# A change to a kernel

A Trainium2 kernel in raw Bass. Each change is traced through the code before it is run; then its result is given, and at the end why.

## The inputs

From the reference program:

~~~python
kernel_name = 'mk_xattn_ffn_d1_seqx_r2_27e98e'
~~~

The reference program's inputs, by name, type and shape:

~~~text
x: float32 [1, 4096, 512]
ctx_1024: float32 [1, 3202, 512]
L0_xattn_Wq: float32 [512, 512]
L0_xattn_bq: float32 [512]
L0_xattn_Wk: float32 [512, 512]
L0_xattn_bk: float32 [512]
L0_xattn_Wv: float32 [512, 512]
L0_xattn_bv: float32 [512]
L0_xattn_Wo: float32 [512, 512]
L0_xattn_bo: float32 [512]
L0_ffn_W_experts: float32 [8, 512, 512]
L0_ffn_b_experts: float32 [8, 512]
L0_ffn_W_router: float32 [8, 512]
L0_ffn_b_router: float32 [8]
~~~

## The kernel

This version passes the check below. Parts that the changes do not touch are left out, as marked.

~~~python
from contextlib import ExitStack
import concourse.bass as bass
from concourse import mybir
F32 = mybir.dt.float32
F32R = mybir.dt.float32r
U32 = mybir.dt.uint32
ROW = 516
RSTD_AT, SHIFT_AT, MIX_AT = 512, 513, 514
I32 = mybir.dt.int32
ALU = mybir.AluOpType
ACT = mybir.ActivationFunctionType
AX = mybir.AxisListType
ds = bass.ds
P = 128
CH = 512
EPS = 1e-5
HEADS, DH = 16, 32
HG = P // DH
WIDEST = 30.0
# ... lines 20 to 29 stand in the diff
WO_ITS, WO_LOW_AT, BO_IT = (4, 5, 6, 7), 9, 9
FIRST_HIGH_TILE, FIRST_LOW_AT = 20, 15
AHEAD_TILES = 2
SHIFT_PART = 2
TERMS = ((0, 0), (0, 1), (1, 0))
PIECE_ENDS = (1, 4, 7, 10, 13, 16, 19, 22)
def build_program(nc, x, ctxT, Wq, bq, Wk, bk, Wv, bv, Wo, bo, WeT, be, WrT, br, out):
    L, D = x.shape
    S = ctxT.shape[1]
    KT = D // P
    NG = HEADS // HG
    NC = L // CH
    NSC = -(-S // CH)
    NT = -(-S // P)
    SP_ = NT * P
    LAST = S - (NT - 1) * P
    NE = br.shape[0]
    SCALE = float(DH) ** -0.5
    TPC = CH // P
# ... lines 49 to 52 left out
    v_d = dram("v_scratch", [P, NT, D], F32)
# ... lines 54 to 59 left out
    with ctx:
# ... lines 61 to 64 left out
        psum = ctx.enter_context(nc.psum_tensor("psum", [P, 8, CH], F32))
# ... lines 66 to 69 left out
        q_st = [until_slots.enter_context(nc.sbuf_tensor("q_st0", [P, HG, CH], F32R, side="right"))]
# ... lines 71 to 83 left out
        o_stored = sem("o_stored")
        shared_rows = sb("shared_rows", [P, 4, CH], F32)
        last = last_results(sb, sem, dram, shared_rows, o_d, o_stored)
        q_st.append(until_slots.enter_context(nc.sbuf_tensor("q_st1", [P, HG, CH], F32R, side="right")))
# ... lines 88 to 94 left out
def projections(nc, mem, sb0, sem, psum, ident, ident_ready, unbounded, g):
    L, D, S, KT, NG, NC, NSC, NT, LAST, TPC = (g[n] for n in "L D S KT NG NC NSC NT LAST TPC".split())
    x, ctxT, kh_d, kl_d, v_d, qh_d, ql_d, SCALE = (g[n] for n in "x ctxT kh_d kl_d v_d qh_d ql_d SCALE".split())
    last_w = S - (NSC - 1) * CH
    with mem:
# ... lines 100 to 123 left out
        q_norms = sb("q_norms", [P, NC], F32)
# ... lines 125 to 188 left out
        with nc.Block() as block:
            @block.sync
            def _(sp):
# ... lines 192 to 203 left out
                sp.dma_start(bv_all[:], g["bv"].rearrange("(o n) -> o n", o=1).to_broadcast([P, D])).then_inc(bias_in, 16)
# ... lines 205 to 208 left out
                def store_kv(c, b, w):
# ... lines 210 to 216 left out
                    else:
# ... lines 218 to 220 left out
                        sp.dma_start(v_d[0:LAST, ds(c * TPC + full, 1), :], v_sb[b][0:LAST, full:full + 1, :]).then_inc(v_stored[b], 16)
# ... lines 222 to 251 left out
                for js in (range(half), range(half, NG)):
                    sp.wait_ge(q_hi, (NC - 1) * NG + js.stop)
                    sp.wait_ge(q_lo, (NC - 1) * NG + js.stop)
                    for dst, made in ((qh_d, o_hi), (ql_d, o_lo)):
                        sp.dma_start(dst[:, js.start:js.stop, ds((NC - 1) * CH, CH)],
                                     made[(NC - 1) % 2][:, js.start:js.stop, :].bitcast(F32)).then_inc(q_stored[(NC - 1) % 2], 16)
                sp.wait_ge(q_stored[0], 32)
                load_queries(sp, g, 0, 0, g["q_in"][0])
                for b in range(2):
                    sp.wait_ge(k_stored[b], 32 * ((NSC + 1 - b) // 2))
                    sp.wait_ge(v_stored[b], 16 * ((NSC + 1 - b) // 2 + (1 - b)))
                    sp.wait_ge(q_stored[b], 32 * (NC // 2 + b))
            @block.gpsimd
            def _(pool):
# ... lines 266 to 269 left out
                def square(c, b, w, hi, squared, summed):
                    for j in range(NG):
# ... lines 272 to 275 left out
                        pool.tensor_tensor(squares[:, j, 0:w], h, h, ALU.mult).then_inc(squared, 1)
# ... lines 277 to 291 left out
            def _(act):
# ... lines 293 to 310 left out
                act.activation(w_hi[2][:], w_raw[2][:], ACT.Copy).then_inc(w_hi_ready, 1)
# ... lines 312 to 325 left out
                def x_split(c, b):
                    for k in range(KT):
                        act.wait_ge(x_turned, c * KT + (k + 1))
                        act.activation(a_hi[b][:, k, :], psum[:, k, :], ACT.Copy).then_inc(x_hi, 1)
# ... lines 330 to 351 left out
            def _(dve):
# ... lines 353 to 383 left out
                for j in range(NG):
                    for h in range(HG):
                        dve.memset(of_head[h * DH:(h + 1) * DH, j, HG * j + h:HG * j + h + 1].bitcast(F32), 1.0).then_inc(selector, 1)
# ... lines 387 to 398 left out
                def ln(c, b, i):
                    base = c * LN_STEPS
                    n = [0]
                    def step(ins, wait=True):
                        n[0] += 1
                        ins.then_inc(ln_step, 1)
                        if wait:
                            dve.wait_ge(ln_step, base + n[0])
# ... lines 407 to 422 left out
                    for t in range(TPC):
                        ins = dve.tensor_scalar(xn[b][:, t, :], xn[b][:, t, :], mv[:, t, 0:1], rstd[:, t:t + 1],
                                                ALU.subtract, ALU.mult)
# ... lines 426 to 453 left out
                q_search(NC - 1)
                dve.wait_ge(k_searched, NSC)
                dve.wait_ge(q_searched, NC)
# ... lines 457 to 459 left out
                dve.tensor_tensor(norms[:], k_norm[:], q_norm[:], ALU.mult).then_inc(fold, 1)
# ... lines 461 to 465 left out
                dve.tensor_scalar(too_wide[:], too_wide[:], -1.0, 1.0, ALU.mult, ALU.add).then_inc(fold, 1)
# ... lines 467 to 470 left out
            def _(pe):
                def products(bank, m, n, lhs, rhs):
                    terms = [(k, a, b) for k in range(KT) for a, b in ((0, 0), (0, 1), (1, 0))]
                    for q, (k, a, b) in enumerate(terms):
                        mm = pe.matmul(psum[0:m, bank, 0:n], lhs[a](k), rhs[b](k), start=q == 0, stop=q == len(terms) - 1)
                    return mm
                def sum_squares(c, bank, w, squared, summed):
                    pe.wait_ge(squared, (c + 1) * NG)
                    for j in range(NG):
                        mm = pe.matmul(psum[:, bank, 0:w], of_head[:, j, :], squares[:, j, 0:w], start=j == 0, stop=j == NG - 1)
                    mm.then_inc(summed, 1)
# ... lines 482 to 497 left out
                for k in range(KT):
# ... lines 499 to 505 left out
                    for j in range(NG):
                        terms = ((w_hi, a_hi), (w_hi, a_lo), (w_lo, a_hi))
                        for n, (W, A) in enumerate(terms):
                            mm = pe.matmul(psum[:, j, :], W[0][:, k, j * P:(j + 1) * P], A[0][:, k, :],
                                           start=k == 0 and n == 0, stop=last and n == len(terms) - 1)
                        if last:
                            mm.then_inc(k_mm, 1)
# ... lines 513 to 524 left out
                def turn(c, b):
                    pe.wait_ge(xn_ready, c + 1)
                    pe.wait_ge(x_lo, c * KT)
                    for k in range(KT):
                        if k == Q_SUM_BANK and not (isinstance(c, int) and c < 2):
                            pe.wait_ge(q_searched, c - 1)
                        for t in range(TPC):
                            mm = pe.transpose(psum[:, k, t * P:(t + 1) * P], xn[b][:, t, k * P:(k + 1) * P], ident[:])
                        mm.then_inc(x_turned, 1)
# ... lines 534 to 554 left out
                    q_products(c, b, range(half, NG))
                q_chunks(pe, q_chunk)
                pe.wait_ge(q_searched, NC - 1)
                sum_squares(NC - 1, Q_SUM_BANK, CH, q_squared, q_summed)
# ... lines 559 to 565 stand in the diff
    sums_ready = sem("sums_ready")
    sums_copied = sem("sums_copied")
    bounced = sem("bounced")
    sums_spread = sem("sums_spread")
    inverted = sem("inverted")
    inv_in = sem("inv_in")
    o_left = sem("o_left")
    o_final = sem("o_final")
    return locals()
def load_queries(sp, g, b, it, count):
    for part, src in enumerate((g["qh_d"], g["ql_d"])):
        sp.dma_start(g["q_st"][b][:, part, :].bitcast(F32), src.rearrange("p j l -> p (j l)")[:, ds(it * CH, CH)]).then_inc(count, 16)
def load_shift(sp, g, b, it, count):
    sp.dma_start(g["q_st"][b][0:P:DH, SHIFT_PART, :].bitcast(F32),
# ... lines 580 to 587 left out
def split_attended_high(act, g, i):
# ... lines 589 to 591 left out
    act.activation(attended_parts(g["q_st"], i)[0], attended(g["q_st"], i // 2)[:, :, i % 2, :].bitcast(F32), ACT.Copy).then_inc(g["attended_high"], 1)
# ... lines 593 to 596 left out
def project_rows(pe, psum, g, i, bank):
# ... lines 598 to 603 left out
    for t, (j, A, W) in enumerate(terms):
        mm = pe.matmul(psum[:, bank, :], A[:, j, :], W[:, j, :], start=False, stop=t == len(terms) - 1)
    mm.then_inc(g["wo_mm"], 1)
def store_result(eng, a, j, c):
    place = a["o_d"].rearrange("n (a d) k r -> n d a k r", d=DH)
    b, k = c % 2, c // 2
    for h in range(HG):
        eng.dma_start(place[ds(j * HG + h, 1), :, 2 * b:2 * b + 2, ds(k, 1), :].rearrange("o d a x r -> (o d) a (x r)"),
# ... lines 612 to 618 stand in the diff
    pool.wait_ge(a["inverted"], it + 1)
# ... lines 620 to 626 stand in the diff
def normalise(dve, a, it):
# ... lines 628 to 634 stand in the diff
    NIT = NG * NC
    NT = NT - 1
    REST = HG * LAST
    REST_ROWS = 2 * DH + REST
    STEPS = NT + 1
    FILLS = 7 + HG
    ident = g["ident"]
    O_BANK, LAST_SUM_BANK = ATTENDED_BANK, FIRST_BANK
    results = g["last"]
    TPC = CH // P
    STORES = HG * 16
    with mem:
# ... lines 647 to 651 left out
        v_st = sb("v_st", [P, NT, P], F32)
        ones = sb("ones", [P, DH], F32)
        one_raw = sb("one_raw", [P, D], F32)
        rest_k_raw = sb("rest_k_raw", [P, NG, 2, LAST], F32)
        rest_k = sb("rest_k", [P, NG, 2, 3 * DH], F32R)
        rest_shift = sb("rest_shift", [P, 3 * DH], F32R)
        rest_v = sb("rest_v", [REST_ROWS, NG, P], F32R)
        rest_raw = sb("rest_raw", [REST_ROWS, NG, P], F32)
        rest_probs = sb("rest_probs", [REST_ROWS, CH], F32)
        rest_split = sb("rest_split", [REST_ROWS, CH], F32R)
        probs = sb("probs", [P, P_RING, HG, CH], F32)
# ... lines 663 to 665 left out
        recip, o_sb = (results[n] for n in "recip o_sb".split())
# ... lines 667 to 669 left out
        cuts = [0, *PIECE_ENDS, NT]
        pieces = [(a, b - a) for a, b in zip(cuts, cuts[1:])]
        K_PIECES = len(pieces)
        piece_of = {a: n for n, (a, _) in enumerate(pieces)}
# ... lines 674 to 696 left out
        pv_done = sem("pv_done")
        added = sem("added")
        sums_ready, sums_copied, o_final, o_left = (results[n] for n in "sums_ready sums_copied o_final o_left".split())
        small_in, wo_in, wo_hi_ready, wo_lo_ready, o_stored = (
            g[n] for n in "small_in wo_in wo_hi_ready wo_lo_ready o_stored".split())
        wo_hi, wo_lo, wr, bo_pair, br_all = (g[n] for n in "wo_hi wo_lo wr bo_pair br_all".split())
        bo_high_ready, rest_in = g["bo_high_ready"], g["rest_in"]
        def load_k(sp, j, first, n, count):
            for part, src in enumerate((kh_d, kl_d)):
                sp.dma_start(k_st[:, part:part + 1, first:first + n].bitcast(F32), src[:, ds(j, 1), first:first + n]).then_inc(count, 16)
# ... lines 707 to 720 stand in the diff
            return rests_piled(it) + 16 * i if i else rests_piled(it) - 16 * HG
        summed = [t for t in range(NT) if t not in PILED]
        tile_adds = len(summed) - 2
        adds = tile_adds + 2
        def p_slot(it, t):
            return (it * NT + t) % P_RING
# ... lines 727 to 738 left out
        with nc.Block() as block:
            @block.gpsimd
            def _(pool):
                pool.memset(bo_pair[:, D:].bitcast(F32), 0.0).then_inc(picks_filled, 1)
                pool.wait_ge(picks_filled, 1)
                for r in (0, DH):
                    pool.memset(bo_pair[r:r + 1, D:].bitcast(F32), 1.0).then_inc(picks_filled, 1)
                pool.wait_ge(picks_filled, 3)
# ... lines 747 to 753 stand in the diff
                                       rest_split[DH:DH + REST, :].bitcast(F32), ALU.subtract).then_inc(rest_ready, 1)
                    pool.wait_ge(rest_ready, it + 1)
                def pile_first(it):
                    t = PILED[0]
                    pool.wait_ge(exp_done, it * STEPS + place(t) + 1)
                    if it > 0:
                        pool.wait_ge(added, it * adds)
                    pool.dma_start(out=pile[:], in_=probs[:, p_slot(it, t)]).then_inc(piled, 16)
                    pool.wait_ge(piled, tile_piled(it, 0))
                    for h in range(HG):
                        rows = slice(h * LAST, (h + 1) * LAST)
                        pool.dma_start(out=pile[rows, h, :], in_=rest_probs[rows, :], accum_op=ALU.add).then_inc(piled, 16)
                def pile_up(it, i):
                    t = PILED[i]
                    pool.wait_ge(exp_done, it * STEPS + place(t) + 1)
# ... lines 769 to 783 stand in the diff
                        pool.wait_ge(bo_high_ready, 2)
            @block.sync
            def _(sp):
                def queries(it, b, shifted):
# ... lines 788 to 790 left out
                def keys(j, before, n, shifted):
                    a, m = pieces[n]
                    if before is not None:
                        sp.wait_ge(s_ready, before * STEPS + place(a + m - 1) + 1)
                    sp.wait_ge(k_in[n % 2], 32 * (key_arrivals(j, n, shifted) - 1))
                    load_k(sp, j, a * P, piece_end(n) - a * P, k_in[n % 2])
                def values(j, before, n):
                    a, m = pieces[n]
                    if before is not None:
                        sp.wait_ge(pv_done, before * NT + (a + m))
                    sp.wait_ge(v_in[n % 2], 16 * (arrivals(j, n) - 1))
                    sp.dma_start(v_st[:, a:a + m, :], v_d[:, a:a + m, ds(j * P, P)]).then_inc(v_in[n % 2], 16)
                def result(it):
                    j, c = divmod(it, NC)
                    sp.wait_ge(o_final, it + 1)
                    store_result(sp, results, j, c)
# ... lines 807 to 810 left out
                def step(it, shifted):
                    j, c = divmod(it, NC)
                    reload = c == NC - 1 and j + 1 < NG
                    if reload:
# ... lines 815 to 822 stand in the diff
                            sp.wait_ge(wo_lo_ready, n)
                        if n < NG:
                            sp.dma_start(one_raw[:], g["Wo"][n * P:(n + 1) * P, :]).then_inc(wo_in, 16)
                        else:
                            sp.dma_start(one_raw[:], g["bo"].rearrange("(o n) -> o n", o=1).to_broadcast([P, D])).then_inc(small_in, 16)
                    if FILL_FROM <= it < FILL_FROM + FILL_ITS:
                        fill_table(it - FILL_FROM)
                    if reload:
                        keys(j + 1, it, K_PIECES - 1, shifted)
                    if it + 2 < NIT:
                        sp.wait_ge(s_ready, (it + 1) * STEPS)
                        queries(it + 2, it % 2, shifted)
                    if reload:
                        values(j + 1, it, K_PIECES - 1)
                def weighted(shifted):
# ... lines 838 to 840 left out
                    for n in range(2, K_PIECES):
                        keys(0, None, n, shifted)
                        values(0, None, n)
                        if n == REST_AFTER:
                            sp.wait_ge(filled, FILLS)
                            for o in (0, DH, 2 * DH):
                                for h in range(HG):
                                    sp.dma_start(rest_raw[o + h * LAST:o + (h + 1) * LAST, :, h * DH:(h + 1) * DH],
                                                 v_d[0:LAST, NT, :].rearrange("p (j x) -> p j x", j=NG)[:, :, h * DH:(h + 1) * DH]).then_inc(rest_in, 16)
                    queries(1, 1, shifted)
                    sp.dma_start(wr[:], g["WrT"].rearrange("(k p) e -> p k e", p=P)).then_inc(small_in, 16)
                    sp.dma_start(br_all[:], g["br"].rearrange("(o n) -> o n", o=1).to_broadcast(list(br_all.shape))).then_inc(small_in, 16)
                    for it in range(NIT - 1):
                        step(it, shifted)
                    sp.wait_ge(s_ready, (NIT - 1) * STEPS)
                    load_attended(sp, g, 0)
                    step(NIT - 1, shifted)
                load_k(sp, 0, 0, piece_end(0), first_k_in)
                load_k(sp, 0, piece_end(0), piece_end(1) - piece_end(0), k_in[1])
                sp.dma_start(v_st[:, 0:pieces[0][1], :], v_d[:, 0:pieces[0][1], 0:P]).then_inc(first_v_in, 16)
                values(0, None, 1)
                for part, src in enumerate((kh_d, kl_d)):
                    sp.dma_start(rest_k_raw[:, :, part, :], src[:, :, S - LAST:S]).then_inc(rest_k_in, 16)
                with sp.If(sp.value_load(unbounded[0:1, 0:1], min_val=0, max_val=1) == 1):
# ... lines 865 to 867 left out
                    with sp.Fori(0, NG) as j:
                        sp.wait_ge(ma_mm, j * (NC * TPC * HG * 2))
                        load_k(sp, j, 0, S, ma_k_in)
                        with sp.Fori(0, NC) as c:
                            sp.wait_ge(ma_mm, j * (NC * TPC * HG * 2) + c * (TPC * HG * 2))
                            load_queries(sp, g, 0, j * NC + c, ma_q_in)
                            sp.wait_ge(ma_neg, j * NC + c + 1)
# ... lines 875 to 877 left out
                    sp.wait_ge(ma_stored, NIT * HG * 16)
# ... lines 879 to 884 left out
                sp.wait_ge(s_ready, NIT * STEPS)
                load_attended(sp, g, 1)
                sp.wait_ge(o_stored, (NIT - 1) * STORES)
                sp.wait_ge(g["table_filled"], 32 * FILL_ITS)
            @block.scalar
            def _(act):
                act.preload_act_table(ACT.Exp)
                def fetch(it):
                    act.wait_ge(pv_done, (it + 1) * NT)
                    if it > 1:
                        act.wait_ge(o_stored, (it - 1) * STORES)
# ... lines 896 to 904 stand in the diff
                        act.wait_ge(rest_ready, it)
                        act.wait_ge(piled, rests_piled(it - 1))
                    act.activation(rest_probs[:], psum[0:REST_ROWS, rest_bank(it), :], ACT.Exp, bias=-WIDEST, scale=SCALE).then_inc(exp_done, 1)
                def step(it):
                    for t in range(NT):
                        if t == REST_TILE:
# ... lines 911 to 922 stand in the diff
                            act.wait_ge(rest_in, 16 * 3 * HG)
                            act.activation(rest_v[:], rest_raw[:], ACT.Copy).then_inc(rest_v_stage, 1)
                        if it == BO_IT and t == BO_TILE:
                            act.wait_ge(small_in, 48)
                            act.activation(bo_pair[:, 0:D], one_raw[:], ACT.Copy).then_inc(bo_high_ready, 1)
                        act.wait_ge(s_ready, it * STEPS + place(t) + 1)
                        if it * NT + t >= P_RING:
                            was, u = divmod(it * NT + t - P_RING, NT)
                            act.wait_ge(pv_done, was * NT + u + 1)
                            if u in PILED:
                                act.wait_ge(piled, tile_piled(was, PILED.index(u)))
                            else:
                                act.wait_ge(added, was * adds + add_of(u) + 1)
                        p = p_slot(it, t)
                        act.activation(probs[:, p, 0, :], psum[:, FIRST_BANK, :], ACT.Exp, bias=-WIDEST, scale=SCALE).then_inc(first_done, 1)
                        act.activation(probs[:, p, 1:HG, :], psum[:, bank(it, t, 1):bank(it, t, 1) + HG - 1, :], ACT.Exp, bias=-WIDEST, scale=SCALE).then_inc(exp_done, 1)
                for it in range(NIT):
                    step(it)
                split_attended_high(act, g, 1)
                fetch(NIT - 1)
            @block.vector
            def _(dve):
# ... lines 945 to 952 left out
                for h in range(HG):
                    dve.memset(rest_shift[h * DH:h * DH + 1, :].rearrange("p (o x) -> p o x", x=DH)[:, :, h * LAST:(h + 1) * LAST].bitcast(F32), 1.0).then_inc(filled, 1)
                dve.wait_ge(filled, FILLS)
                with dve.If(dve.value_load(unbounded[0:1, 0:1], min_val=0, max_val=1) == 1):
                    with dve.Fori(0, NIT) as it:
# ... lines 958 to 971 left out
                        dve.tensor_scalar(neg[:], mxx[:], -1.0, None, ALU.mult).then_inc(ma_neg, 1)
                def rest_places(h):
                    return rest_k[h * DH:(h + 1) * DH].rearrange("p j a (o x) -> p (j a) o x", x=DH)[:, :, :, h * LAST:(h + 1) * LAST]
                def build_rest_keys():
                    dve.wait_ge(rest_k_in, 32)
                    for h in range(HG):
                        dve.tensor_copy(rest_places(h), rest_k_raw[h * DH:(h + 1) * DH].rearrange("p j a x -> p (j a) x").unsqueeze(2)
                                        .to_broadcast([DH, NG * 2, 3, LAST])).then_inc(rest_k_built, 1)
                def add(it, k):
                    t = summed[k + 2]
                    into = odd_sums if k % 2 else even_sums[it % 2]
                    dve.wait_ge(exp_done, it * STEPS + place(t) + 1)
# ... lines 984 to 989 left out
                    a = probs[:, p_slot(it, summed[k])] if k < 2 else into[:]
                    nc.vector.tensor_tensor(into[:], a, probs[:, p_slot(it, t)], ALU.add).then_inc(added, 1)
# ... lines 992 to 997 left out
                    nc.vector.tensor_tensor(total[:], total[:], pile[:], ALU.add).then_inc(added, 1)
                def step(it):
                    for k in range(tile_adds):
                        if k == REST_V_AT and it == 0:
# ... lines 1002 to 1012 stand in the diff
                            dve.tensor_tensor(wo_lo[:, n], one_raw[:], wo_hi[:, n].bitcast(F32), ALU.subtract).then_inc(wo_lo_ready, 1)
                        if k == FIRST_LOW_AT and it == NIT - 1:
                            split_attended_low(dve, g, 0)
                    merge(it)
                build_rest_keys()
                for it in range(NIT):
# ... lines 1019 to 1021 left out
            def _(pe):
                def products(it, t, h, term, start, stop):
                    part, of = TERMS[term]
                    rows = slice(h * DH, (h + 1) * DH)
                    return nc.tensor.matmul(psum[:, bank(it, t, h), :], k_st[rows, part, t * P:(t + 1) * P], q_st[it % 2][rows, of, :], start=start, stop=stop)
                def scores(it, t, shifted):
                    if t == 0:
                        pe.wait_ge(q_in[it % 2], queries_in(it, shifted))
                    if it + t == 0:
# ... lines 1031 to 1037 stand in the diff
                    for term in range(len(TERMS)):
                        last = term == len(TERMS) - 1 and not shifted
                        for h in range(HG):
                            mm = products(it, t, h, term, term == 0, last)
                    if shifted:
                        for h in range(HG):
                            row = slice(h * DH, h * DH + 1)
                            mm = nc.tensor.matmul(psum[:, bank(it, t, h), :], shift_ones[row, :], q_st[it % 2][row, SHIFT_PART, :], start=False, stop=True)
                    mm.then_inc(s_ready, 1)
                def rest_scores(it, shifted):
                    b, j = it % 2, it // NC
                    pe.wait_ge(exp_done, it * STEPS + place(REST_TILE - 2) + 1)
# ... lines 1050 to 1052 left out
                    for term, (part, of) in enumerate(TERMS):
                        mm = nc.tensor.matmul(psum[0:REST_ROWS, rest_bank(it), :], rest_k[:, j, part, 0:REST_ROWS], q_st[b][:, of, :],
                                              start=term == 0, stop=term == len(TERMS) - 1 and not shifted)
                    if shifted:
                        mm = nc.tensor.matmul(psum[0:REST_ROWS, rest_bank(it), :], rest_shift[:, 0:REST_ROWS], q_st[b][:, SHIFT_PART, :], start=False, stop=True)
                    mm.then_inc(s_ready, 1)
                def weigh_rest(it):
# ... lines 1060 to 1066 stand in the diff
                    return mm
                def weigh(it, t):
                    if it + t == 0:
                        pe.wait_ge(first_v_in, 16)
                    elif t in piece_of:
                        n = piece_of[t]
                        pe.wait_ge(v_in[n % 2], 16 * arrivals(it // NC, n))
                    pe.wait_ge(exp_done, it * STEPS + place(t) + 1)
# ... lines 1075 to 1082 stand in the diff
                def ahead(it, t, shifted):
                    if t >= NT:
# ... lines 1085 to 1092 stand in the diff
                def step(it, shifted):
                    for t in range(NT):
                        if it == 0 and t == 0:
# ... lines 1096 to 1104 stand in the diff
                            it = j * NC + c
                            pe.wait_ge(ma_k_in, (j + 1) * 32)
                            pe.wait_ge(ma_q_in, (it + 1) * 32)
                            k = 0
                            for t in range(TPC):
                                for h in range(HG):
                                    rows = slice(h * DH, (h + 1) * DH)
                                    for half in range(2):
# ... lines 1113 to 1117 left out
                                        for b in range(4 * half, min(4 * half + 4, -(-S // CH))):
                                            w = min(CH, S - b * CH)
                                            for term, (part, of) in enumerate(TERMS):
                                                mm = pe.matmul(psum[:, b, 0:w], q_st[0][rows, of, t * P:(t + 1) * P],
                                                               k_st[rows, part, b * CH:b * CH + w], start=term == 0, stop=term == len(TERMS) - 1)
                                        mm.then_inc(ma_mm, 1)
                    pe.wait_ge(ma_q_in, (NIT * 2 + 3) * 16)
                    pe.wait_ge(filled, FILLS)
                    for it in range(NIT):
                        step(it, True)
                with pe.Else():
                    for it in range(NIT):
# ... lines 1130 to 1132 left out
                pe.wait_ge(exp_done, NIT * STEPS)
                project_rows(pe, psum, g, 0, 0)
                sum_probs(NIT - 1)
def routed_experts(nc, sb, sem, psum, ident, g):
    L, D, KT, NE = (g[n] for n in "L D KT NE".split())
    NTL = L // P
    K = 2
# ... lines 1140 to 1144 left out
    before = sb("picked_before", [P, NTL + 1, K, NE], F32R)
# ... lines 1146 to 1159 left out
def route_tokens(nc, mem, sb0, sem, psum, ident, g, h):
    D, KT, NG, NE = (g[n] for n in "D KT NG NE".split())
    x, WeT, wr, br_all = (g[n] for n in "x WeT wr br_all".split())
    small_in, results, psum_sums = g["small_in"], g["last"], psum[:, 7, :]
    LAST = (HEADS // HG) * (g["L"] // CH) - 1
    STORES = HG * 16
    NTL, K, table, we_hi, we_lo, picked, before, mix = (h[n] for n in "NTL K table we_hi we_lo picked before mix".split())
# ... lines 1167 to 1169 left out
    NGR = NTL // G4
    TURN = 2
    ROUTE, SHARE, SCALE, CHOOSE, COUNT, EXPS, WEIGHTS = 6, 7, 5, 8, 10, 10, 11
    STEPS = (NGR - 1) * G4 + WEIGHTS + 1
    WO_BANKS, T_BANK, PART_BANK, R_BANK = 4, 4, 6, 7
# ... lines 1175 to 1177 left out
    with mem:
# ... lines 1179 to 1183 left out
        turned_rows = g["shared_rows"]
        parts = sb("parts", [P, G4 * P], F32)
        wr_wide = sb("wr_wide", [P, KT, DH], F32)
# ... lines 1187 to 1231 left out
        with nc.Block() as block:
# ... lines 1233 to 1275 left out
            def _(act):
                def split_high(n):
                    k, e = piece(n)
                    act.wait_ge(we_in[n % RING], 16 * (n // RING + 1))
                    act.activation(we_hi[:, k, e, :], we_raw[n % RING][:], ACT.Copy).then_inc(we_hi_ready, 1)
# ... lines 1281 to 1285 left out
                def copy_turned(i):
# ... lines 1287 to 1290 left out
                    act.activation(turned_rows[:, :, u * P:(u + 1) * P], psum[:, T_BANK + i % 2, :].rearrange("p (k n) -> p k n", k=KT),
                                   ACT.Copy).then_inc(copied, 1)
                def copy_parts(q):
# ... lines 1294 to 1296 left out
                    act.activation(parts[:], psum[:, PART_BANK, :], ACT.Copy).then_inc(parts_copied, 1)
# ... lines 1298 to 1304 left out
                act.wait_ge(results["o_final"], LAST + 1)
                store_result(act, results, HEADS // HG - 1, LAST % (g["L"] // CH))
                for i in range(STEPS):
# ... lines 1308 to 1311 left out
                    if i == TURN:
                        act.wait_ge(results["o_stored"], (LAST + 1) * STORES)
# ... lines 1314 to 1328 left out
            def _(dve):
                n = h["chained"]
                def step(ins):
                    n[0] += 1
                    ins.then_inc(chain, 1)
                    dve.wait_ge(chain, n[0])
# ... lines 1335 to 1353 left out
                def scale(q):
                    dve.wait_ge(rstd_ready, q + 1)
                    step(dve.tensor_tensor(tmp[:], rstd[:], rstd[:], ALU.mult))
                    step(dve.tensor_tensor(tmp[:], tmp[:], var[:], ALU.mult))
                    step(dve.tensor_scalar(tmp[:], tmp[:], -0.5, 1.5, ALU.mult, ALU.add))
                    step(dve.tensor_tensor(rows[q % 2][:, :, RSTD_AT], rstd[:], tmp[:], ALU.mult))
                    dve.scalar_tensor_tensor(out=rows[q % 2][:, :, SHIFT_AT], in0=mv[:, :, 0], scalar=-1.0, in1=rows[q % 2][:, :, RSTD_AT],
                                             op0=ALU.mult, op1=ALU.mult).then_inc(rows_ready, 1)
                def choose(q):
                    r = rows[q % 2]
                    dve.wait_ge(rows_ready, q + 1)
                    step(dve.tensor_tensor(of_shift[:], r[:, :, SHIFT_AT:SHIFT_AT + 1].to_broadcast([P, G4, NE]),
                                           wr_sums[:].unsqueeze(1).to_broadcast([P, G4, NE]), ALU.mult))
                    step(dve.tensor_tensor(of_shift[:], of_shift[:], br_all[:].unsqueeze(1).to_broadcast([P, G4, NE]), ALU.add))
                    dve.wait_ge(routed, 1 + q + 1)
                    step(dve.tensor_tensor(logits[:], psum[:, R_BANK, 0:G4 * NE].rearrange("p (u e) -> p u e", u=G4),
                                           r[:, :, RSTD_AT:RSTD_AT + 1].to_broadcast([P, G4, NE]), ALU.mult))
# ... lines 1371 to 1376 left out
                    dve.tensor_tensor(below[:], top[:], top[:, :, 0:1].to_broadcast([P, G4, 8]), ALU.subtract).then_inc(below_ready, 1)
                def count(q):
# ... lines 1379 to 1384 left out
                    step(dve.tensor_tensor(picked[:, q * G4:(q + 1) * G4], number[:].unsqueeze(1).unsqueeze(1).to_broadcast([P, G4, K, NE]),
                                           at[:].unsqueeze(3).to_broadcast([P, G4, K, NE]), ALU.is_equal))
                    for u in range(q * G4, (q + 1) * G4):
                        step(dve.tensor_tensor(before[:, u + 1], before[:, u].bitcast(F32), picked[:, u].bitcast(F32), ALU.add))
                def weights(q):
                    dve.wait_ge(ex_ready, q + 1)
                    step(dve.tensor_reduce(total[:], below[:], AX.X, ALU.add))
                    step(dve.reciprocal(total[:], total[:]))
                    dve.tensor_tensor(mix[:, q * G4:(q + 1) * G4, :], below[:, :, 0:K], total[:].unsqueeze(2).to_broadcast([P, G4, K]),
                                      ALU.mult).then_inc(mix_ready, 1)
                def beside(i):
# ... lines 1396 to 1400 left out
                    if i == 1:
# ... lines 1402 to 1404 left out
                        step(dve.tensor_scalar(before[:, 0], lane[:, 0:K * NE].rearrange("p (k e) -> p k e", k=K), 0.0, None, ALU.mult))
                    if i == 2:
                        step(dve.tensor_tensor(fold[:], ident[:, 0:NE], ident[:, DH:DH + NE], ALU.add))
                        for k in range(2, KT):
                            ins = dve.tensor_tensor(fold[:], fold[:], ident[:, k * DH:k * DH + NE], ALU.add)
                            if k == KT - 1:
                                ins.then_inc(router_ready, 1)
                            else:
                                step(ins)
                    if i == 3:
                        dve.wait_ge(routed, 1)
# ... lines 1416 to 1425 stand in the diff
                            split_attended_low(dve, g, i + 2)
                        residual(i)
                        beside(i)
                        if i % 2:
# ... lines 1430 to 1441 left out
            def _(pe):
# ... lines 1443 to 1446 left out
                def turn(i):
# ... lines 1448 to 1451 left out
                    for k in range(KT):
                        mm = pe.transpose(psum[:, T_BANK + i % 2, k * P:(k + 1) * P], rows[q % 2][:, u, k * P:(k + 1) * P], ident[:])
                    mm.then_inc(turned, 1)
                def route(q):
# ... lines 1456 to 1460 left out
                    for k in range(KT):
                        mm = pe.matmul(psum[k * DH:(k + 1) * DH, PART_BANK, :], wr_wide[:, k, :], turned_rows[:, k, :], start=True, stop=True)
                    mm.then_inc(parted, 1)
                def share(q):
# ... lines 1465 to 1467 left out
                    for u in range(G4):
                        mm = pe.matmul(psum[:, R_BANK, u * NE:(u + 1) * NE], parts[:, u * P:(u + 1) * P], fold[:], start=True, stop=True)
                    mm.then_inc(routed, 1)
                pe.wait_ge(small_in, 48)
                for i in range(STEPS):
                    if 0 < i < NTL:
                        project(i)
                    if i == 2:
                        pe.wait_ge(router_ready, 2)
                        pe.wait_ge(results["o_final"], LAST + 1)
                        for k in range(KT):
                            mm = pe.matmul(psum[:, R_BANK, 0:NE], all_one, wr[:, k, :], start=k == 0, stop=k == KT - 1)
                        mm.then_inc(routed, 1)
# ... lines 1481 to 1486 left out
def mix_experts(nc, mem, sb0, sem, psum, ident, g, h):
    D, KT, NE, L, out = (g[n] for n in "D KT NE L out".split())
    NTL, K, NS, table, we_hi, we_lo, picked, before, mix = (h[n] for n in "NTL K NS table we_hi we_lo picked before mix".split())
# ... lines 1490 to 1492 left out
    NGR = NTL // G4
# ... lines 1494 to 1497 left out
    RANK_BANK, COUNT_BANK, PLACE_BANK, T_BANK = 0, 1, 2, 4
    OUT_BANKS = (6, 7, 0, 1)
# ... lines 1500 to 1503 left out
    with mem:
# ... lines 1505 to 1527 left out
        rows_flat = g["shared_rows"][:].rearrange("p n c -> p (n c)")
        xs = [rows_flat[:, b * D:(b + 1) * D] for b in range(2)]
        place = xs[0].rearrange("p (i k e) -> p i k e", k=K, e=NE)
# ... lines 1531 to 1556 left out
        with nc.Block(no_gpsimd_drain=True) as block:
            @block.sync
            def _(sp):
                for e in range(NE):
                    sp.dma_start(be_all[:, e, :], g["be"][e:e + 1, :].to_broadcast([P, D])).then_inc(be_in, 16)
# ... lines 1562 to 1614 left out
            def _(act):
# ... lines 1616 to 1622 left out
                def high(s):
# ... lines 1624 to 1626 left out
                    act.activation(x_hi[s % 2], psum[:, T_BANK + s % 2, :].rearrange("p (k n) -> p k n", k=KT), ACT.Copy).then_inc(xh_done, 1)
                act.wait_ge(counted, 4)
                for b in range(HOLD):
                    act.activation(hold[b][:, 0:ROW].rearrange("p (u n) -> p u n", u=G4),
                                   h["lane_wide"][:].unsqueeze(1).to_broadcast([P, G4, P + 1]), ACT.Copy, scale=0.0).then_inc(counted, 1)
# ... lines 1632 to 1641 left out
            def _(dve):
                c = h["chained"]
                def step(ins):
                    c[0] += 1
                    ins.then_inc(chain, 1)
                    dve.wait_ge(chain, c[0])
                def mark_tiles(k, q):
# ... lines 1649 to 1652 left out
                    dve.tensor_tensor(at_tile[m % 2], lane[:, 0:NSE].unsqueeze(1).to_broadcast([P, G4, NSE]),
                                      tile_of[:, us, k:k + 1].to_broadcast([P, G4, NSE]), ALU.is_equal).then_inc(marked, 1)
# ... lines 1655 to 1660 left out
                def index(k):
# ... lines 1662 to 1667 left out
                    dve.tensor_scalar(near[k][:], row_of[:], 2.0, None, ALU.mult).then_inc(indexed, 1)
# ... lines 1669 to 1746 left out
            def _(pe):
# ... lines 1748 to 1754 left out
                def turn(s):
# ... lines 1756 to 1758 left out
                    for k in range(KT):
                        mm = pe.transpose(psum[:, T_BANK + s % 2, k * P:(k + 1) * P], xs[s % 2][:, k * P:(k + 1) * P], ident[:])
# ... lines 1761 to 1764 left out
                def multiply(s, e):
# ... lines 1766 to 1770 left out
                    for t, (k, A, W) in enumerate(terms):
                        mm = pe.matmul(psum[:, OUT_BANKS[s % 4], :], A[s % 2][:, k, :], W[:, k, ds(e, 1), :].rearrange("p o n -> p (o n)"),
# ... lines 1773 to 1815 left out
~~~

## The check

Each version is built for the chip and then run in the instruction-level simulator with its race detector on. The run must end, and the outputs must be finite and agree with the reference within bounds. A version can fail by a data race, a semaphore race, a deadlock, NaN or inf, wrong values, a read of memory that it has not written, or a refusal by the build. The simulator fills memory that was never written with NaN and refuses most reads of bytes that still belong to an earlier tile. The race detector takes semaphore waits and drains, with what follows from them, as order. Queue order serves between TensorE's matmuls and transposes, except in the row-tile case below; on another engine it does not order a compute instruction's write after an earlier compute instruction's read, whatever the distance. It also counts as data races, when nothing orders them, two engines on one PSUM bank and 32-partition quadrant, reads included; two matmuls from different row tiles of one tiling mode into one bank and quadrant; and two Pool instructions in which different Q7 cores both read or both write the same 16 partitions, the cores being counted from each operand's start partition. A wait on an engine's compute instruction covers its earlier compute instructions. Most reads of SBUF or PSUM bytes last written under another tensor's name are refused, padding included.

## Change 1, to the kernel above

~~~diff
--- before.py
+++ after.py
@@ -20,10 +20,10 @@
 SLACK = 1.02
 P_RING = 9
 FIRST_BANK, SETS, ATTENDED_BANK = 7, (0, 3), 6
-REST_TILE, SUM_TILE = 2, 5
+REST_TILE, CATCH_UP_TILES = 2, (12, 5)
 PILED = (4, 9, 14, 19)
-REST_V_AT, REST_AT = 13, 21
-INVERT_AT, NORMALISE_AT = 7, 12
+REST_V_AT = 13
+INVERT_AT, NORMALISE_AT, LATE_INVERT_AT, LATE_NORMALISE_AT = 7, 12, 14, 18
 REST_AFTER = 5
 FILL_FROM, FILL_ITS = 9, 8
 REST_V_TILE, BO_TILE = 16, 8
@@ -559,7 +559,7 @@
                 pe.wait_ge(fold, 3)
                 pe.transpose(psum[0:1, K_SUM_BANK, 0:P], norms[:], ident[:]).then_inc(norms_turned, 1)
 def last_results(sb, sem, dram, shared_rows, o_d, o_stored):
-    recip, o_sb = shared_rows[:, 0, :], [shared_rows[:, 1 + b, :] for b in range(2)]
+    recip, o_sb = [shared_rows[:, 3 * b, :] for b in range(2)], [shared_rows[:, 1 + b, :] for b in range(2)]
     spread = sb("spread", [P, CH // DH], F32)
     spread_inv = sb("spread_inv", [P, CH // DH], F32)
     sum_d, inv_d = (dram(name, [HG, CH], F32) for name in ("sum_scratch", "inv_scratch"))
@@ -612,7 +612,7 @@
                       a["o_sb"][c % 2][h * DH:(h + 1) * DH, :].rearrange("p (a r) -> p a r", a=2)).then_inc(a["o_stored"], 16)
 def spread_sums(pool, a, it):
     pool.wait_ge(a["sums_copied"], it + 1)
-    pool.dma_start(a["sum_d"], a["recip"][0:P:DH, :]).then_inc(a["bounced"], 16)
+    pool.dma_start(a["sum_d"], a["recip"][it % 2][0:P:DH, :]).then_inc(a["bounced"], 16)
     pool.wait_ge(a["bounced"], it * 32 + 16)
     pool.dma_start(a["spread"][:], a["sum_d"].rearrange("h (p f) -> (h p) f", p=DH)).then_inc(a["sums_spread"], 16)
 def broadcast_inverses(pool, a, it):
@@ -620,7 +620,7 @@
     pool.dma_start(a["inv_d"].rearrange("h (p f) -> (h p) f", p=DH), a["spread_inv"][:]).then_inc(a["bounced"], 16)
     pool.wait_ge(a["bounced"], it * 32 + 32)
     for h in range(HG):
-        pool.dma_start(a["recip"][h * DH:(h + 1) * DH, :], a["inv_d"][h:h + 1, :].to_broadcast([DH, CH])).then_inc(a["inv_in"], 16)
+        pool.dma_start(a["recip"][it % 2][h * DH:(h + 1) * DH, :], a["inv_d"][h:h + 1, :].to_broadcast([DH, CH])).then_inc(a["inv_in"], 16)
 def invert_sums(dve, a, it):
     dve.wait_ge(a["sums_spread"], it * 16 + 16)
     dve.reciprocal(a["spread_inv"][:], a["spread"][:]).then_inc(a["inverted"], 1)
@@ -628,7 +628,7 @@
     dve.wait_ge(a["inv_in"], it * (16 * HG) + 16 * HG)
     dve.wait_ge(a["o_left"], it + 1)
     o = a["o_sb"][it % 2]
-    dve.tensor_tensor(o, o, a["recip"], ALU.mult).then_inc(a["o_final"], 1)
+    dve.tensor_tensor(o, o, a["recip"][it % 2], ALU.mult).then_inc(a["o_final"], 1)
 def attention(nc, mem, sb0, sem, psum, unbounded, g):
     S, SP_, NG, NC, NT, LAST, SCALE, D, L = (g[n] for n in "S SP_ NG NC NT LAST SCALE D L".split())
     kh_d, kl_d, v_d, qh_d, ql_d, shift_d = (g[n] for n in "kh_d kl_d v_d qh_d ql_d shift_d".split())
@@ -707,14 +707,22 @@
         assert LAST == 2
         def place(t):
             return t + (t >= REST_TILE)
+        catch_up = {NIT - 2: CATCH_UP_TILES[0], NIT - 1: CATCH_UP_TILES[1]}
+        assert REST_TILE < min(CATCH_UP_TILES)
+        def summed_in(it):
+            return ([it - 2] if 2 <= it < NIT - 1 else []) + ([it - 1] if it in catch_up else [])
         def fills_before(it, t):
-            return it * (STEPS + 1) + place(t) + (t >= SUM_TILE)
+            return it * STEPS + (it == NIT - 1) + place(t) + (it in catch_up and t >= catch_up[it])
         def bank(it, t, h):
             return SETS[fills_before(it, t) % 2] + h - 1 if h else FIRST_BANK
         def rest_bank(it):
             return SETS[(fills_before(it, REST_TILE) - 1) % 2]
         def sum_bank(it):
-            return SETS[(fills_before(it + 1, SUM_TILE) - 1) % 2] if it + 1 < NIT else LAST_SUM_BANK
+            if it == NIT - 1:
+                return LAST_SUM_BANK
+            if it + 1 in catch_up:
+                return SETS[(fills_before(it + 1, catch_up[it + 1]) - 1) % 2]
+            return rest_bank(it + 2) + 1
         def rests_piled(it):
             return 16 * (it * (len(PILED) + HG) + 1 + HG)
         def tile_piled(it, i):
@@ -747,7 +755,7 @@
                 def split_rest(it):
                     pool.wait_ge(exp_done, it * STEPS + REST_TILE + 1)
                     if it > 0:
-                        pool.wait_ge(pv_done, (it - 1) * NT + REST_AT + 1)
+                        pool.wait_ge(pv_done, it * NT)
                     pool.tensor_copy(rest_split[:], rest_probs[:]).then_inc(rest_high, 1)
                     pool.wait_ge(rest_high, it + 1)
                     pool.tensor_tensor(rest_split[DH:DH + REST, :], rest_probs[DH:DH + REST, :],
@@ -769,15 +777,20 @@
                     pool.wait_ge(piled, tile_piled(it, i - 1) if i > 1 else rests_piled(it))
                     pool.dma_start(out=pile[:], in_=probs[:, p_slot(it, t)], accum_op=ALU.add).then_inc(piled, 16)
                 for it in range(NIT):
+                    finishing = summed_in(it)
                     split_rest(it)
                     pile_first(it)
-                    if it > 0:
-                        spread_sums(pool, results, it - 1)
+                    for n in finishing[:1]:
+                        spread_sums(pool, results, n)
                     pile_up(it, 1)
-                    if it > 0:
-                        broadcast_inverses(pool, results, it - 1)
+                    for n in finishing[:1]:
+                        broadcast_inverses(pool, results, n)
                     pile_up(it, 2)
+                    for n in finishing[1:]:
+                        spread_sums(pool, results, n)
                     pile_up(it, 3)
+                    for n in finishing[1:]:
+                        broadcast_inverses(pool, results, n)
                     if it == BO_IT:
                         pool.wait_ge(bo_high_ready, 1)
                         pool.tensor_tensor(bo_pair[DH:2 * DH, 0:D], one_raw[DH:2 * DH, :], bo_pair[DH:2 * DH, 0:D].bitcast(F32), ALU.subtract).then_inc(bo_high_ready, 1)
@@ -815,8 +828,10 @@
                         for n in range(K_PIECES - 1):
                             keys(j + 1, it, n, shifted)
                             values(j + 1, it, n)
-                    if it > 0:
-                        result(it - 1)
+                    for late, n in enumerate(summed_in(it)):
+                        if late:
+                            sp.wait_ge(o_stored, n * STORES)
+                        result(n)
                     if WO_ITS[0] - 1 <= it <= WO_ITS[-1]:
                         n = it - WO_ITS[0] + 1
                         if n > 0:
@@ -896,9 +911,9 @@
                     act.activation(o_sb[it % 2], psum[:, O_BANK, :], ACT.Copy).then_inc(o_left, 1)
                 def copy_sums(it):
                     act.wait_ge(sums_ready, it + 1)
-                    if it > 0:
-                        act.wait_ge(o_final, it)
-                    act.activation(recip, psum[:, sum_bank(it), :], ACT.Copy).then_inc(sums_copied, 1)
+                    if it > 1:
+                        act.wait_ge(o_final, it - 1)
+                    act.activation(recip[it % 2], psum[:, sum_bank(it), :], ACT.Copy).then_inc(sums_copied, 1)
                 def rest(it):
                     act.wait_ge(s_ready, it * STEPS + REST_TILE + 1)
                     if it > 0:
@@ -911,12 +926,14 @@
                             if it > 0:
                                 fetch(it - 1)
                             rest(it)
-                        if t == SUM_TILE and it > 0:
-                            copy_sums(it - 1)
                             if it in WO_ITS:
                                 n = WO_ITS.index(it)
                                 act.wait_ge(wo_in, 16 * (n + 1))
                                 act.activation(wo_hi[:, n], one_raw[:], ACT.Copy).then_inc(wo_hi_ready, 1)
+                            if it - 2 in summed_in(it):
+                                copy_sums(it - 2)
+                        if t == catch_up.get(it):
+                            copy_sums(it - 1)
                         if t == FIRST_HIGH_TILE and it == NIT - 1:
                             split_attended_high(act, g, 0)
                         if it == 0 and t == REST_V_TILE:
@@ -1002,11 +1019,11 @@
                             dve.wait_ge(rest_v_stage, 1)
                             dve.tensor_tensor(rest_v[2 * DH:], rest_raw[2 * DH:], rest_v[2 * DH:].bitcast(F32), ALU.subtract).then_inc(rest_v_stage, 1)
                         add(it, k)
-                        if it > 0:
-                            if k == INVERT_AT:
-                                invert_sums(dve, results, it - 1)
-                            if k == NORMALISE_AT:
-                                normalise(dve, results, it - 1)
+                        for late, n in enumerate(summed_in(it)):
+                            if k == (LATE_INVERT_AT if late else INVERT_AT):
+                                invert_sums(dve, results, n)
+                            if k == (LATE_NORMALISE_AT if late else NORMALISE_AT):
+                                normalise(dve, results, n)
                         if k == WO_LOW_AT and it in WO_ITS:
                             n = WO_ITS.index(it)
                             dve.wait_ge(wo_hi_ready, n + 1)
@@ -1031,7 +1048,7 @@
                         pe.wait_ge(first_k_in, 32 * (1 + shifted))
                     elif t in piece_of:
                         pe.wait_ge(k_in[piece_of[t] % 2], 32 * key_arrivals(it // NC, piece_of[t], shifted))
-                    if t in (REST_TILE, SUM_TILE):
+                    if t in (REST_TILE, catch_up.get(it)):
                         pe.wait_ge(exp_done, it * STEPS + place(t - 1) + 1)
                     elif it * NT + t >= 1:
                         pe.wait_ge(first_done, it * NT + t)
@@ -1060,7 +1077,7 @@
                     pe.wait_ge(rest_ready, it + 1)
                     if it == 0:
                         pe.wait_ge(rest_v_stage, 2)
-                    nc.tensor.matmul(psum[:, O_BANK, :], rest_v[:, it // NC, :], rest_split[:], start=False, stop=False)
+                    nc.tensor.matmul(psum[:, O_BANK, :], rest_v[:, it // NC, :], rest_split[:], start=False, stop=True).then_inc(pv_done, 1)
                 def over_keys(bank, lhs, rhs, start, stop):
                     for h in range(HG):
                         mm = nc.tensor.matmul(psum[h * DH:(h + 1) * DH, bank, :], lhs(h), rhs(h), start=start, stop=stop)
@@ -1075,8 +1092,9 @@
                     if t == 0:
                         pe.wait_ge(o_left, it)
                     p = p_slot(it, t)
-                    over_keys(O_BANK, lambda h: v_st[:, t, h * DH:(h + 1) * DH], lambda h: probs[:, p, h, :], t == 0,
-                              t == NT - 1).then_inc(pv_done, 1)
+                    mm = over_keys(O_BANK, lambda h: v_st[:, t, h * DH:(h + 1) * DH], lambda h: probs[:, p, h, :], t == 0, False)
+                    if t < NT - 1:
+                        mm.then_inc(pv_done, 1)
                 def sum_probs(it):
                     pe.wait_ge(added, (it + 1) * adds)
                     over_keys(sum_bank(it), lambda h: ones[:], lambda h: even_sums[it % 2][:, h, :], True, True).then_inc(sums_ready, 1)
@@ -1085,8 +1103,12 @@
                         it, t = it + 1, t - NT
                     if it < NIT:
                         if t == REST_TILE:
+                            if it > 0:
+                                weigh_rest(it - 1)
                             rest_scores(it, shifted)
-                        if t == SUM_TILE and it > 0:
+                            if it - 2 in summed_in(it):
+                                sum_probs(it - 2)
+                        if t == catch_up.get(it):
                             pe.wait_ge(exp_done, it * STEPS + place(t - 2) + 1)
                             sum_probs(it - 1)
                         scores(it, t, shifted)
@@ -1096,9 +1118,9 @@
                             for u in range(AHEAD_TILES):
                                 ahead(0, u, shifted)
                         ahead(it, t + AHEAD_TILES, shifted)
-                        if t == REST_AT:
-                            weigh_rest(it)
                         weigh(it, t)
+                    if it == NIT - 1:
+                        weigh_rest(it)
                 with pe.If(pe.value_load(unbounded[0:1, 0:1], min_val=0, max_val=1) == 1):
                     with pe.Fori(0, NG) as j:
                         with pe.Fori(0, NC) as c:
@@ -1416,10 +1438,10 @@
                         step(dve.tensor_copy(wr_sums[:], psum[:, R_BANK, 0:NE]))
                 split_attended_low(dve, g, 2)
                 dve.wait_ge(results["sums_ready"], LAST + 1)
-                step(dve.reciprocal(results["recip"], psum_sums))
+                step(dve.reciprocal(results["recip"][LAST % 2], psum_sums))
                 dve.wait_ge(results["o_left"], LAST + 1)
                 o = results["o_sb"][LAST % 2]
-                dve.tensor_tensor(o, o, results["recip"], ALU.mult).then_inc(results["o_final"], 1)
+                dve.tensor_tensor(o, o, results["recip"][LAST % 2], ALU.mult).then_inc(results["o_final"], 1)
                 for i in range(STEPS):
                     if i < NTL:
                         if 0 < i < NTL - 2:
~~~

### Trace

1. Hunks in order.
 - Constants: SUM_TILE becomes CATCH_UP_TILES (12, 5), REST_AT goes, late invert/normalise indices 14 and 18 come.
 - `recip` becomes two views, shared_rows rows 0 and 3; `o_sb` stays on rows 1 and 2. spread, broadcast and normalise take `recip[it % 2]`.
 - `fills_before`, `sum_bank`: sums of it-2 go beside the rest scores; catch-up in NIT-2 and NIT-1.
 - Pool: split_rest waits `pv_done, it * NT`; finishing order changes.
 - SP: result per summed_in, with an o_stored wait if late.
 - ACT: copy_sums moves and waits `o_final, it - 1`; the wo_hi split moves to REST_TILE.
 - DVE: finishing indices.
 - PE: weigh_rest becomes the last product of an iteration and makes the last pv_done increment.
 - route_tokens: `recip[LAST % 2]`.

2. Sizes. HG = 4, NG = 4. FILL_FROM 9 with 8 fills needs NIT of at least 17; L = 4096 (NC = 8, NIT = 32) fits and is used as the example. PIECE_ENDS reaches 22. The v_stored count `(NSC + 1 - b) // 2 + (1 - b)` gives the last even chunk two stores, so that chunk has a full tile before the two-row rest. With NSC = 7 the reduced NT is at least 25. Then STEPS = 26, summed has 21 tiles, tile_adds = 19, adds = 21.

3. Is `k == 18` ever reached? k runs 0..18 at NT = 25, so normalise(29) runs on the last k of iteration 30. With NT = 24 it would never run, but step 2's store count excludes 24.

4. Which sums run where? summed_in(0) and (1) are empty, (2) = [0], (29) = [27], (30) = [28, 29], (31) = [30]; 31 is left to route_tokens. Each sum is taken once and in order, so sums_ready, o_final and inv_in count correctly.

5. PSUM parity. Iteration 30 adds one fill from tile 12 on: tile 24 has index 780+25+1 = 806, and iteration 31 starts at 807. Rest of 31 is 809 after tile 1's 808. Alternation holds. sum_bank(28) = rest_bank(30)+1; sum_bank(29) is the fill before tile 12 of 30; sum_bank(30) is the fill before tile 5 of 31.

6. Does the sum beside the rest meet a reader? rest_scores waits for exp_done of tile 0, whose set both reuse; the sum follows on PE. ACT reads the rest bank while PE writes the next bank, a different one. The set is refilled by tile 3, which waits `first_done, it * NT + 3`, made by tile 2; ACT issues rest and copy_sums before that, so the wait covers them. Tile 2 takes tile 1's set after `place(t - 1) + 1`. At tile 12 the sum waits for tile 10 and tile 12 for tile 11; tile 13 waits for first_done of 12, after copy_sums.

7. even_sums: sum_probs(it-2) now reads `even_sums[it % 2]` in iteration it, the buffer add(it, 0) writes. add(it, 0) waits for exp_done of tile summed[2] = 2. ACT's exponential waits for s_ready of scores(it, 2), issued by PE after that sum_probs. A wait on that matmul covers the earlier ones, so the read is over. Lines 984-989 are left out, but this chain does not need them. sum_probs(29) reads buffer 1 while iteration 30 writes buffer 0; add(31, 0) comes after it.

8. pv_done: 24 tile increments plus weigh_rest give NT per iteration. weigh_rest(it-1) runs in ahead(it, 2), at t = 0 of step(it), before `weigh(it, 0)` restarts O_BANK. fetch(it-1) waits for it*NT, and weigh(it, 0) waits for o_left. Tile 24's increment is now weigh_rest's; PE order makes it cover tile 24. The Trainium skill's PSUM page says a product without first_mm adds where bits are set: tile 0 set all four quadrants, so the rest adds onto the sums.

9. Does this deadlock? weigh_rest(it-1) needs split_rest(it-1), which needs exp_done of its rest and weigh_rest(it-2). ACT reaches tiles 0 and 1 of iteration it without fetch, as rest_scores needs. ACT at tile 8 needs pv_done it*NT, already met. SP's last values piece waits for (it+1)*NT, made at the start of step(it+1); queries and earlier key pieces for that iteration are issued before this wait. weigh_rest(31) follows the loop, ahead of fetch(31). No cycle appears.

10. rest_split is overwritten only after `pv_done, it * NT`, which is weigh_rest(it-1)'s increment. rest_probs keeps its rest_ready and piled waits.

11. Removed order: copy_sums(n) no longer waits for normalise(n-1). Can sum_d, spread or inv_d be overwritten early? Pool passes broadcast(n-1) before spread(n); its `inverted` wait implies that sums_spread landed and the reciprocal read spread. Its bounced wait ends the read of spread_inv. inv_d is rewritten after inverted(n), which DVE makes after normalise(n-1) waited for inv_in: k = 14 after k = 12 in iteration 30, k = 7 after iteration 30's k = 18. All three close.

12. recip[n % 2] is refilled after o_final n-1, which is normalise(n-2). copy_sums(29) needs 28, reached in iteration 29, so the catch-up does not stall. Row 3 lies outside o_sb and is fully written by ACT first. route_tokens uses row 3 for LAST = 31; sums_ready(32) follows `added`, which follows normalise(29)'s read. copy_turned waits for all o_stored.

13. o_sb: fetch(m) waits for results 0..m-2, issued by iteration m; fetch(31) needs 0..29, issued in step 30. Can o_stored waits mix increments? result(n) normally follows copy_sums(n), behind fetch(n+1), which waited n*STORES. result(29) has the explicit wait of 29*STORES. For result(30) the printed chain gives only 29*STORES through fetch(30), while fetch(31) waits for 30*STORES, so result(29) and result(30) might overlap. load_attended(sp, g, 0) stands between them on SP; its body is left out. This dependence is the same as the earlier version's for that pair, and remains a doubt.

14. Late chain in iteration 30: copy_sums(29) at tile 12, spread after pile_up 2 (tile 14), invert at k = 14 (tile 20), broadcast after pile_up 3 (tile 19), normalise at k = 18 (tile 24). Each need is earlier than its consumer. wo_hi at tile 2 needs the load issued in step(it-1), which waits only for the previous wo_lo.

15. No certain fault emerges. The riskiest new access is sum_probs(it-2) reading even_sums beside add(it, 0), closed by the exp_done wait on tile 2; the residual doubt is o_stored at result(30). The forecast is a pass.

Verdict before the run: it passes the check (chance of passing: 78 in 100).

### Result

The version passed the check. It also gave the right result on a Trainium2 chip.

## Why change 1 passed

A near version failed with a semaphore race:

~~~text
SemaphoreRace: SP (I-4557) increments semaphore 159:o_stored from 1856 to 1872 and is not ordered after Activation (I-8755)'s wait for it >= 1856, which can be met by SP (I-4552) (incremented it to 1808), SP (I-4553) (incremented it to 1824), SP (I-4554) (incremented it to 1840), SP (I-4555) (incremented it to 1856) and also by SP (I-4553) (incremented it to 1824), SP (I-4554) (incremented it to 1840), SP (I-4555) (incremented it to 1856) and this update: on hardware the wait may pass after either.
~~~

From that version to this one:

~~~diff
--- before.py
+++ after.py
@@ -829,5 +829,7 @@
                             keys(j + 1, it, n, shifted)
                             values(j + 1, it, n)
-                    for n in summed_in(it):
+                    for late, n in enumerate(summed_in(it)):
+                        if late:
+                            sp.wait_ge(o_stored, n * STORES)
                         result(n)
                     if WO_ITS[0] - 1 <= it <= WO_ITS[-1]:
~~~

The easiest place to break is the catch-up in iteration `NIT - 2`, where `summed_in` returns two iterations and SP issues two results in succession.

The message's numbers fit: `STORES` is `HG * 16` = 64, and 1856 = 29 × 64. That is `fetch(30)`'s wait `(it - 1) * STORES`, so with NIT = 32 the Activation instruction is likely `fetch(30)`. SP I-4552 to I-4555 are likely `result(28)`, ending at 1856, and I-4557 the first store of `result(29)`.

In the near version `result(29)` could start while `result(28)` was in flight. `copy_sums(29)` sits behind `fetch(29)`, which waited for only 28 × 64 = 1792. A store of `result(29)` could then stand in for one of `result(28)`, and `fetch(30)` could rewrite `o_sb[0]` while it was still being read.

The added `sp.wait_ge(o_stored, n * STORES)`, with n = 29, holds the second result until all four stores of the first have landed. The deciding rule is in the message: the wait may pass after either set. The Trainium skill's DMA page says the same of DMAs in flight sharing a semaphore. The near version on a chip is not run.

The trace in hindsight. The forecast was right. Step 13 decided it: "result(29) has the explicit wait of 29*STORES", and the near version's message shows what that wait prevents. Step 15 ranked another access as riskiest.

Step 14 is false in "which waits only for the previous wo_lo": in `step(it-1)` SP first passes `result(it-3)` and its `sp.wait_ge(o_final, it + 1)`, here `o_final` >= it - 2. That is met in iteration it - 1, so the step's conclusion stands.

Step 2's exclusion of NT = 24 and step 12's "copy_turned waits for all o_stored" rested partly on left-out lines. The open doubt about `result(29)` against `result(30)` is settled for the checker by the pass; the ordering line is not printed. The message's 1856 agrees with NIT = 32.

To carry over. When a rescheduled kernel issues two batches of DMAs back to back on one shared counting semaphore, check each wait on an intermediate count: increments of the second batch that are ordered neither after that wait nor after the increments it counts may stand in for the first's.
